# A change to a kernel

A Trainium2 kernel in raw Bass. Each change is traced through the code before it is run; then its result is given, and at the end why.

## The inputs

From the reference program:

~~~python
kernel_name = 'mk_seq_postln_d1_jaxref_r8_635b28'
~~~

The reference program's inputs, by name, type and shape:

~~~text
L0_attn_hidden_states: float32 [4, 256, 512]
L0_attn_in_proj_w: float32 [18560, 512]
L0_attn_conv_w: float32 [10240, 1, 4]
L0_attn_conv_b: float32 [10240]
L0_attn_dt_bias: float32 [128]
L0_attn_A_log: float32 [128]
L0_attn_D: float32 [128]
L0_attn_norm_w: float32 [8192]
L0_attn_out_proj_w: float32 [512, 8192]
L0_ffn_gate_wq: int32 [1376, 512]
L0_ffn_gate_scale: float32 [1376]
L0_ffn_up_wq: int32 [1376, 512]
L0_ffn_up_scale: float32 [1376]
L0_ffn_down_wq: int32 [512, 1376]
L0_ffn_down_scale: float32 [512]
~~~

## The kernel

This version passes the check below. Parts that the changes do not touch are left out, as marked.

~~~python
from contextlib import ExitStack
import numpy as np
import concourse.bass as bass
from concourse import mybir
P = 128
F32, F32R, I32 = mybir.dt.float32, mybir.dt.float32r, mybir.dt.int32
ALU = mybir.AluOpType
ACT = mybir.ActivationFunctionType
AX = mybir.AxisListType
BATCH, L, HID = 4, 256, 512
TOK = BATCH * L
NH, HD, NG, NST = 128, 64, 8, 128
DIN = NH * HD
TAPS = 4
EPS = 1e-5
KC = HID // P
TT = TOK // P
NBLK = DIN // P
GB = NBLK // NG
HALF = TOK // 2
Q = P // 2
NCH = L // Q
PAIR = 2
SC = 5 * Q
FFN = 1376
FB = -(-FFN // P)
LATE = 8
FIRST = 1
MASKED = -1.0e30
STAIR = 32
def piece(c):
    v = 0 if c in (0, 3) else 1
    n = L - c * Q
    o = 0 if c < 2 else SC - n
    return v, slice(o, o + n)
def seq_of(s):
    return 4 * s - 2
def build(nc, hid_t, hid_n, dt_pack, bc_pack, in_pack, out_pack, gu_pack, down_pack, ffn_scale,
          down_scale, causal, ident_in, out):
    g_scratch = nc.dram_tensor("g_scratch", [NG, P, 2 * PAIR * SC], F32).ap()
    cum_scratch = nc.dram_tensor("cum_scratch", [NH, BATCH, 2, 2 * SC], F32).ap()
    with ExitStack() as ctx:
        def sb(name, shape, dt=F32):
            return ctx.enter_context(nc.sbuf_tensor(name, shape, dt))
        def sem(name):
            return ctx.enter_context(nc.semaphore(name))
        x_hi = sb("x_hi", [P, KC, TOK])
        x_lo = sb("x_lo", [P, KC, TOK])
        w_raw = sb("w_raw", [P, 2, 1034])
        w_hi = sb("w_hi", [P, 2, 1024])
        w_lo = sb("w_lo", [P, 2, 1024])
        wo_raw = sb("wo_raw", [P, 2, 514])
        wo_hi = sb("wo_hi", [P, GB, HID])
# ... lines 54 to 58 left out
        g_act = work[:, (GB + 2) * TOK:(GB + 4) * TOK].rearrange("p (k t) -> p k t", k=2)
        h_sb = work[:, 0:FB * TOK].rearrange("p (k t) -> p k t", k=FB)
        g_stage = work[:, 0:2 * BATCH * SC].rearrange("p (r v c) -> p r v c", r=2, v=2 * PAIR)
        dt_relu, dt_e, dt_l, dt_t = (work[:, (3 + i) * TOK:(4 + i) * TOK] for i in range(4))
        yt_hi = sb("yt_hi", [P, 2, 4, P])
        yt_lo = sb("yt_lo", [P, 2, 4, P])
        acc = sb("acc", [P, TT, HID])
        x_raw = acc[:, :, :].rearrange("p a b -> p (a b)").rearrange("p (k t) -> p k t", k=KC)
        dt_tok = sb("dt_tok", [P, TT, NH])
        g_sb = sb("g_sb", [P, 2 * PAIR, SC])
        cum_i = sb("cum_i", [P, 2, 2, 2, SC])
        neg_cum_j = sb("neg_cum_j", [P, TT, NH])
        xc = sb("xc", [P, 2, HALF])
        xs = sb("xs", [P, 2, TT, P])
        m_sb = sb("m_sb", [P, 8, SC])
# ... lines 74 to 86 left out
        mv = sb("mv", [P, TT, 2])
        var = sb("var", [P, TT])
        std_inv = sb("std_inv", [P, TT])
        fsc = sb("fsc", [P, 2, FB])
        ip = ctx.enter_context(nc.psum_tensor("ip", [P, 2, 512], F32))
        tr = ctx.enter_context(nc.psum_tensor("tr", [P, 2, 512], F32))
        df = ctx.enter_context(nc.psum_tensor("df", [P, 2, 512], F32))
        yp = ctx.enter_context(nc.psum_tensor("yp", [P, 2, 512], F32))
        SS = 448
        x_in, c_in, acc_in, g_in = [[sem(f"x_in{c}_{q}") for q in range(2)] for c in range(KC)], sem("c_in"), sem("acc_in"), sem("g_in")
        dtp_in = sem("dtp_in")
        raw_in = [sem("raw_in_even"), sem("raw_in_odd")]
        wo_in = [sem("wo_in_even"), sem("wo_in_odd")]
        cum_in = [sem("cum_in0"), sem("cum_in1")]
        g_stored = [sem("g_stored_even"), sem("g_stored_odd")]
        cum_stored, out_stored = sem("cum_stored"), sem("out_stored")
        pool_const, stair_done, x_hi_done, x_lo_done = sem("pool_const"), sem("stair_done"), sem("x_hi_done"), sem("x_lo_done")
        w_hi_done, w_lo_done, prm_done = sem("w_hi_done"), sem("w_lo_done"), sem("prm_done")
        wo_scaled = sem("wo_scaled")
        wo_hi_done, wo_lo_done = sem("wo_hi_done"), sem("wo_lo_done")
        ip_done, ip_free = sem("ip_done"), sem("ip_free")
        dt_pool, cum_turned = sem("dt_pool"), sem("cum_turned")
        dt_act, dt_dve, dt_ready = sem("dt_act"), sem("dt_dve"), sem("dt_ready")
        tap0_done, conv_done, tanh_done, silu_done = sem("tap0_done"), sem("conv_done"), sem("tanh_done"), sem("silu_done")
        gtanh_done, bc_done = sem("gtanh_done"), sem("bc_done")
        g_mm, g_evac, g_masked = sem("g_mm"), sem("g_evac"), sem("g_masked")
        tr_done, tr_free = sem("tr_done"), sem("tr_free")
        exp_done, m_done, scan_go, diag_done = sem("exp_done"), sem("m_done"), sem("scan_go"), sem("diag_done")
        y_free, y_mul = sem("y_free"), sem("y_mul")
        yhi_done, ylo_done, yt_used = sem("yhi_done"), sem("ylo_done"), sem("yt_used")
        sq_done, red_done, ss_done, ms_done, inv_done = (sem(n) for n in ("sq_done", "red_done", "ss_done", "ms_done", "inv_done"))
        out_done, out_free = sem("out_done"), sem("out_free")
        stat_done, aggr_done, normed = sem("stat_done"), sem("aggr_done"), sem("normed")
        ln_var, ln_inv = sem("ln_var"), sem("ln_inv")
        fsc_done, dsc_in = sem("fsc_done"), sem("dsc_in")
        xt_done, xt_hi, xt_lo = sem("xt_done"), sem("xt_hi"), sem("xt_lo")
        f_raw_in, fd_raw_in = [sem("f_raw_in_even"), sem("f_raw_in_odd")], [sem("fd_raw_in_even"), sem("fd_raw_in_odd")]
        f_hi, f_lo, fd_hi, fd_lo = sem("f_hi"), sem("f_lo"), sem("fd_hi"), sem("fd_lo")
        fd_scaled = sem("fd_scaled")
        fg_done, fu_done, fg_evac, fh_done = sem("fg_done"), sem("fu_done"), sem("fg_evac"), sem("fh_done")
        h_hi, h_lo, h_used, fo_done, fo_free = (sem(n) for n in ("h_hi", "h_lo", "h_used", "fo_done", "fo_free"))
        def late_down(n):
            return x_hi[:, n - LATE, 0:HID], x_lo[:, n - LATE, 0:HID]
        def group_loop(engine):
            return nc.Fori(0, NG - 1, engines=bass.OrderedEngineSet([engine.engine]), hint_back_edge=True)
        block = ctx.enter_context(nc.Block())
        def r(ap):
            return ap.bitcast(F32R)
        def bc_bank(j):
            return (ip if j < 2 else yp)[:, j % 2, :]
        def bc_act(par):
            return x_act if par else g_act
        def by_piece(x):
            return x.rearrange("p (b c t) -> p c b t", b=PAIR, c=NCH)
        def in_pieces(x):
            return x.rearrange("p (c b t) -> p c b t", b=PAIR, c=NCH)
        def one_of_pairs(x, p):
            return x.rearrange("p (s b t) -> p b s t", b=PAIR, t=Q)[:, p]
        def xq(q):
            return xc[:, :, q * L:(q + 1) * L]
        def chunk_tile(c):
            return c // 2, 4 * (c % 2)
        @block.sync
        def _(sp):
            sp.dma_start(w_raw[:, 0, 0:HID], dt_pack[:, 0:HID]).then_inc(raw_in[0], 16)
            for q in range(2):
                o = slice(q * HALF, (q + 1) * HALF)
                for c in range(KC):
                    sp.dma_start(x_raw[:, c, o], hid_t[:, c, o]).then_inc(x_in[c][q], 16)
                if q == 0:
                    sp.dma_start(dtp[:, :], dt_pack[:, HID:HID + 2]).then_inc(dtp_in, 16)
            sp.dma_start(w_raw[:, 1, :], bc_pack[0]).then_inc(raw_in[1], 16)
            sp.dma_start(mask[:, :, :], causal).then_inc(c_in, 16)
            sp.dma_start(ident[:, :], ident_in).then_inc(c_in, 16)
            sp.dma_start(fsc[:, :, :], ffn_scale).then_inc(c_in, 16)
            def raw_free(s):
                sp.wait_ge(w_lo_done, s - 1)
                sp.wait_ge(prm_done, s - 1)
            def load_bc(s, par):
                raw_free(s)
                sp.dma_start(w_raw[:, par, :], bc_pack[s - 1]).then_inc(raw_in[par], 16)
            def load_in(k, par):
                raw_free(k + 9)
                sp.dma_start(w_raw[:, par, 0:1029], in_pack[k]).then_inc(raw_in[par], 16)
            def store_g(g, par):
                sp.wait_ge(g_masked, g * 4 + 4)
                sp.dma_start(g_scratch[g], g_stage[:, par, :, :]).then_inc(g_stored[par], 16)
            load_bc(2, 0)
            sp.wait_ge(x_lo_done, 2 * KC)
            sp.dma_start(acc[:, :, :], hid_n).then_inc(acc_in, 16)
            load_bc(3, 1)
            with sp.Fori(2, 4) as pair:
                for par in range(2):
                    load_bc(pair * 2 + par, par)
                    store_g(pair * 2 + (par - 4), par)
            load_bc(8, 0)
            store_g(4, 0)
            load_in(0, 1)
            store_g(5, 1)
            load_in(1, 0)
            sp.wait_ge(g_stored[0], 16 * 3)
            sp.dma_start(g_sb[:, :, :], g_scratch[0]).then_inc(g_in, 16)
            def load_out(k, par):
                sp.wait_ge(y_free, k * 2)
                sp.wait_ge(wo_lo_done, k * 2)
                sp.dma_start(wo_raw[:, par, :], out_pack[k]).then_inc(wo_in[par], 16)
            def load_cum(k, q):
                rows = cum_scratch.rearrange("(k h) s r c -> k s r h c", h=2)[k]
                for b in range(PAIR):
                    for stair in range(2):
                        p = b * Q + stair * STAIR
                        sp.dma_start(cum_i[p:p + STAIR, q, :, :, :].rearrange("p h v c -> p h (v c)"),
                                     rows[q * PAIR + b, stair].unsqueeze(0).broadcast_to([STAIR, 2, 2 * SC])).then_inc(cum_in[q], 16)
            sp.wait_ge(stair_done, 1)
            for c in range(NCH):
                v, cols = piece(c)
                o = v * SC + cols.start
                sp.dma_start(cum_scratch[:, :, 1, o:o + STAIR],
                             red[:, 0:STAIR].unsqueeze(1).broadcast_to([P, BATCH, STAIR])).then_inc(cum_stored, 16)
            sp.dma_start(wo_raw[:, 0, :], out_pack[0]).then_inc(wo_in[0], 16)
            sp.wait_ge(dt_dve, 11)
# ... lines 208 to 220 left out
            def one(k, par, ahead=2):
                if ahead >= 2:
                    load_in(k + 2, 1 - par)
                if ahead >= 1:
                    load_out(k + 1, 1 - par)
                    for q in range(2):
                        sp.wait_ge(exp_done, k * 8 + 4 * (q + 1))
                        load_cum(k + 1, q)
# ... lines 229 to 238 left out
            def load_gu(n, par):
                if isinstance(n, int) and n < 2:
                    sp.wait_ge(w_lo_done, NBLK + 9)
                else:
                    sp.wait_ge(f_lo, n - 1)
                sp.dma_start(w_raw[:, par, 0:1024].bitcast(I32), gu_pack[n]).then_inc(f_raw_in[par], 16)
            def load_down(n, par):
                if isinstance(n, int) and n == 0:
                    sp.wait_ge(wo_lo_done, 2 + 2 * NBLK)
                    sp.wait_ge(y_free, 2 + 2 * NBLK)
                    sp.wait_ge(wo_hi_done, NBLK)
                elif isinstance(n, int) and n == 1:
                    pass
                else:
                    sp.wait_ge(fd_lo, n - 1)
                sp.dma_start(wo_raw[:, par, 0:HID].bitcast(I32), down_pack[n]).then_inc(fd_raw_in[par], 16)
# ... lines 255 to 267 left out
            def store_out(t):
                sp.wait_ge(normed, t + (TT + 1))
                sp.dma_start(out[:, t, :], acc[:, t, :]).then_inc(out_stored, 16)
# ... lines 271 to 274 left out
        def _(pool):
# ... lines 276 to 278 left out
            def split_lo(s, par, cols, taps):
                if taps:
                    pool.wait_ge(ip_free, (s - 1) * 4 - 2)
                pool.wait_ge(w_hi_done, s + 1)
                pool.tensor_tensor(r(w_lo[:, par, 0:cols]), w_raw[:, par, 0:cols], w_hi[:, par, 0:cols],
                                   ALU.subtract).then_inc(w_lo_done, 1)
                if taps:
                    pool.tensor_scalar(prm[:, par, 0:taps], w_raw[:, par, 1024:1024 + taps], 0.5, None,
                                       ALU.mult).then_inc(prm_done, 1)
            def inverse_std(n):
                t = n % TT
                pool.wait_ge(ln_var, n + 1)
                pool.tensor_tensor(std_inv[:, t:t + 1], var[:, t:t + 1], neg_half[:, t:t + 1],
                                   ALU.pow).then_inc(ln_inv, 1)
            def mask_g(g, par):
                for v in range(2 * PAIR):
                    pool.wait_ge(g_evac, g * 4 + (v + 3))
                    o = g_stage[:, par, v, :].rearrange("p (a c) -> p a c", a=5)
                    m = mask[:, v % 2, :].rearrange("p (a c) -> p a c", a=5)
                    pool.tensor_tensor(o, o, m, ALU.mult).then_inc(g_masked, 1)
# ... lines 299 to 304 left out
            pool.wait_ge(w_hi_done, 2)
            pool.tensor_tensor(r(w_lo[:, 1, :]), w_raw[:, 1, 0:1024], w_hi[:, 1, :], ALU.subtract).then_inc(w_lo_done, 1)
            pool.tensor_scalar(prm[:, 1, :], w_raw[:, 1, 1024:1034], 0.5, None, ALU.mult).then_inc(prm_done, 1)
            split_lo(2, 0, 1024, 10)
# ... lines 309 to 338 left out
            mask_g(7, 1)
            def inverse_roots(g, final=False):
                for t in range(TT):
                    pool.wait_ge(ms_done, g * TT + (t + 2))
                    pool.tensor_tensor(inv[:, t:t + 1], ms[:, t:t + 1], neg_half[:, t:t + 1],
                                       ALU.pow).then_inc(inv_done, 1)
                    if final:
                        inverse_std(t)
            def gated(k, q, par, kk, g):
                o = slice(q * HALF, (q + 1) * HALF)
                pool.wait_ge(ylo_done, g * (2 * TT) + 1)
                pool.wait_ge(ip_free, k * 4 + (37 + q))
                pool.wait_ge(y_free, k * 2 + 4)
                pool.tensor_tensor(y_sb[:, bass.ds(kk, 1), o], x_act[:, par, o].unsqueeze(1),
                                   g_act[:, par, o].unsqueeze(1), ALU.mult).then_inc(y_mul, 1)
            def one(k, par, kk, g, ahead=True):
                if ahead:
                    split_lo(k + 11, 1 - par, 1024, 5)
                pool.wait_ge(wo_hi_done, k + 1)
                pool.tensor_tensor(r(wo_lo[:, bass.ds(kk, 1), :]), wo_raw[:, par, 0:HID].unsqueeze(1),
                                   wo_hi[:, bass.ds(kk, 1), :], ALU.subtract).then_inc(wo_lo_done, 2)
                gated(k, 0, par, kk, g)
                gated(k, 1, par, kk, g)
# ... lines 362 to 377 left out
        def _(act):
# ... lines 379 to 381 left out
            act.wait_ge(raw_in[0], 16)
            act.copy(r(w_hi[:, 0, 0:HID]), w_raw[:, 0, 0:HID]).then_inc(w_hi_done, 1)
            for q in range(2):
                o = slice(q * HALF, (q + 1) * HALF)
                for c in range(KC):
                    act.wait_ge(x_in[c][q], 16)
                    act.copy(r(x_hi[:, c, o]), x_raw[:, c, o]).then_inc(x_hi_done, 1)
            def split_hi(s, par):
                act.wait_ge(raw_in[par], (s - par) * 8 + 16)
                act.wait_ge(ip_done, (s - 2) * 4 + 2)
                act.copy(r(w_hi[:, par, :]), w_raw[:, par, 0:1024]).then_inc(w_hi_done, 1)
            act.wait_ge(raw_in[1], 16)
            act.copy(r(w_hi[:, 1, :]), w_raw[:, 1, 0:1024]).then_inc(w_hi_done, 1)
            act.wait_ge(dtp_in, 16)
            act.activation(rate[:, :], dtp[:, 1:2], ACT.Exp).then_inc(dt_act, 1)
# ... lines 397 to 404 left out
            def tap0(seq, c, bank, buf, col, par):
                act.wait_ge(ip_done, seq + 1)
                if c is not None:
                    act.wait_ge(bc_done, c + 1)
                act.activation(xq(buf), bank.rearrange("p (b t) -> p b t", b=PAIR), ACT.Identity, bias=prm[:, par, col + 4:col + 5],
                               scale=prm[:, par, col + 3:col + 4]).then_inc(tap0_done, 1)
            def tanh(seq, buf, dst):
                act.wait_ge(ip_free, seq + 1)
                act.activation(in_pieces(dst), xq(buf).rearrange("p b (c t) -> p c b t", c=NCH),
                               ACT.Tanh).then_inc(tanh_done, 1)
            def stage_g(g, par, b, first=False):
                act.wait_ge(g_mm, g * 4 + (b + 1))
                if b == 0 and not first:
                    act.wait_ge(g_stored[par], (g - par) * 8)
                act.copy(g_stage[:, par, b, :], df[:, b % 2, 0:SC]).then_inc(g_evac, 1)
            def conv_bc(s, par, stage=0):
                for j in range(1, 5):
# ... lines 422 to 446 left out
            def gate_tanh(k, q, par):
                act.wait_ge(ip_done, k * 4 + (37 + q))
                act.activation(g_act[:, par, q * HALF:(q + 1) * HALF], ip[:, q, :], ACT.Tanh,
                               scale=0.5).then_inc(gtanh_done, 1)
            def x_tap0(k, q, par):
                act.wait_ge(silu_done, k * 2 + 2)
                tap0(k * 4 + (34 + q), None, ip[:, q, :], q, 0, 1 - par)
            def x_tanh(k, q, par):
                tanh(k * 4 + (34 + q), q, x_act[:, par, q * HALF:(q + 1) * HALF])
# ... lines 456 to 465 left out
            def decay(k, v, heads=(0, 1)):
                q, half = v // 2, v % 2
                act.wait_ge(cum_in[q], k * 64 + 64)
                for h in heads:
                    u, head = 2 * v + h, bass.ds(k * 2 + h, 1)
                    act.wait_ge(m_done, k * 8 + (u + 1))
                    for c in ((0, 3), (1, 2))[half]:
                        _, cols = piece(c)
                        last = act.activation(df[:, u % 2, cols], cum_i[:, q, h, half, cols], ACT.Exp,
                                              bias=neg_cum_j[:, 4 * q + c, head])
                    last.then_inc(exp_done, 1)
            def y_hi(g, c):
                t, b0 = chunk_tile(c)
                act.wait_ge(y_mul, g * (2 * GB) + (2 * (b0 + 4) + FIRST))
                act.wait_ge(yt_used if c % 2 == 0 else out_done, g * TT + (t + 1))
                act.copy(r(yt_hi[:, c % 2, :, :]), y_sb[:, b0:b0 + 4, t * P:(t + 1) * P]).then_inc(yhi_done, 1)
            def one(k, par, kk, g, ahead=2, last=False):
                nxt = 1 - par
                decay(k, 2, heads=(1,))
                decay(k, 3)
                if ahead:
                    act.wait_ge(prm_done, k + 11)
                    x_tap0(k + 1, 0, nxt)
                if last:
                    y_hi(g, 0)
                if ahead == 2:
                    split_hi(k + 11, nxt)
                act.wait_ge(wo_in[par], (k - par) * 8 + 16)
                act.activation(wo_raw[:, par, 0:HID], wo_raw[:, par, 0:HID], ACT.Copy,
                               scale=wo_raw[:, par, HID:HID + 1]).then_inc(wo_scaled, 1)
                if ahead:
                    act.wait_ge(y_mul, k * 2 + 1)
                    x_tap0(k + 1, 1, nxt)
                    x_tanh(k + 1, 0, nxt)
                act.wait_ge(wo_scaled, k + 1)
                act.wait_ge(out_done, g * TT + 1)
                act.copy(r(wo_hi[:, bass.ds(kk, 1), :]), wo_raw[:, par, 0:HID].unsqueeze(1)).then_inc(wo_hi_done, 1)
                if ahead:
                    decay(k + 1, 0, heads=(0,))
                    x_tanh(k + 1, 1, nxt)
                    decay(k + 1, 0, heads=(1,))
                    gate_tanh(k + 1, 0, nxt)
                    if not last:
                        decay(k + 1, 1)
                        decay(k + 1, 2, heads=(0,))
                    gate_tanh(k + 1, 1, nxt)
                if last:
                    y_hi(g, 1)
                    square(g, 0)
            def square(g, t):
                act.wait_ge(red_done, g * TT + (t + 1))
                act.activation(sq[:, :, :], y_sb[:, :, t * P:(t + 1) * P], ACT.Square).then_inc(sq_done, 1)
            def burst(g, final=False):
                if final:
                    gu_hi(0, 0)
                    gu_hi(1, 1)
                for t in range(TT):
                    if t + 1 < TT:
                        y_hi(g, 2 * t + 2)
                        square(g, t + 1)
                        y_hi(g, 2 * t + 3)
                    if not final and t == 2:
                        decay(g * GB + GB, 1)
                    if not final and t == 4:
                        decay(g * GB + GB, 2, heads=(0,))
                    if final and t >= 2:
                        turned_hi(t - 2)
            def gu_hi(n, par):
                act.wait_ge(f_raw_in[par], (n - par) * 8 + 16)
                if isinstance(n, int) and n < 2:
                    act.wait_ge(ip_done, seq_of(NBLK + 9))
                else:
                    act.wait_ge(fu_done, n * 2 - 2)
                act.copy(r(w_hi[:, par, :]), w_raw[:, par, 0:1024].bitcast(I32)).then_inc(f_hi, 1)
            def turned_hi(t):
                act.wait_ge(xt_done, t + 1)
                act.copy(r(x_hi[:, :, t * P:(t + 1) * P]),
                         tr[:, t % 2, :].rearrange("p (k t) -> p k t", k=KC)).then_inc(xt_hi, 1)
            act.wait_ge(g_evac, 2 + NG * BATCH)
            act.wait_ge(tr_free, 4)
            decay(0, 0)
            decay(0, 1)
            decay(0, 2, heads=(0,))
            with group_loop(act) as g:
                with act.Fori(0, GB // 2 - 1) as pair:
                    for par in range(2):
                        one(g * GB + pair * 2 + par, par, pair * 2 + par, g)
                one(g * GB + (GB - 2), 0, GB - 2, g)
                one(g * GB + (GB - 1), 1, GB - 1, g, last=True)
                burst(g)
            with act.Fori(0, GB // 2 - 1) as pair:
                for par in range(2):
                    one(pair * 2 + ((NG - 1) * GB + par), par, pair * 2 + par, NG - 1)
            one(NBLK - 2, 0, GB - 2, NG - 1, ahead=1)
            one(NBLK - 1, 1, GB - 1, NG - 1, ahead=0, last=True)
            burst(NG - 1, final=True)
            def down_hi(n, par, dst):
                act.wait_ge(fd_scaled, n + 1)
                src = wo_raw[:, par, 0:HID]
                if not isinstance(n, int):
                    src = src.unsqueeze(1)
                act.copy(r(dst), src).then_inc(fd_hi, 1)
            def gate_out(n, q):
                act.wait_ge(fg_done, n * 2 + (q + 1))
                act.wait_ge(fh_done, n * 2 + (q + 1))
                act.copy(xc[:, 0, :], ip[:, 0, :]).then_inc(fg_evac, 1)
            turned_hi(TT - 2)
            gate_out(0, 0)
            turned_hi(TT - 1)
            act.wait_ge(out_done, NG * TT + 1)
            down_hi(0, 0, wo_hi[:, 0, :])
            down_hi(1, 1, wo_hi[:, 1, :])
            gate_out(0, 1)
            with act.Fori(1, LATE // 2) as pair:
                for par in range(2):
                    n = pair * 2 + par
                    gu_hi(n, par)
                    gate_out(n - 1, 0)
                    down_hi(n, par, wo_hi[:, bass.ds(n, 1), :])
                    gate_out(n - 1, 1)
            for n in range(LATE, FB):
                gu_hi(n, n % 2)
                gate_out(n - 1, 0)
                gate_out(n - 1, 1)
            gate_out(FB - 1, 0)
            def h_split(t, c, par):
                nb = min(4, FB - 4 * c)
                if c == 1 and not (isinstance(t, int) and t == 0):
                    act.wait_ge(fo_done, t)
                elif c == 2 or not (isinstance(t, int) and t == 0):
                    act.wait_ge(h_used, t * 2 + c // 2)
                act.copy(r(yt_hi[:, par, 0:nb, :]), h_sb[:, 4 * c:4 * c + nb, bass.ts(t, P)]).then_inc(h_hi, 1)
            act.wait_ge(fh_done, 2 * LATE + 1)
            h_split(0, 0, 0)
            h_split(0, 1, 1)
            act.wait_ge(fu_done, 2 * FB - 1)
            down_hi(LATE, 0, late_down(LATE)[0])
            down_hi(LATE + 1, 1, late_down(LATE + 1)[0])
            gate_out(FB - 1, 1)
            act.wait_ge(fh_done, 2 * FB + 1)
            h_split(0, 2, 0)
            down_hi(LATE + 2, 0, late_down(LATE + 2)[0])
            for c in range(3):
                h_split(1, c, (1 + c) % 2)
            with act.Fori(1, TT // 2) as pair:
# ... lines 611 to 613 left out
        def _(dve):
# ... lines 615 to 620 left out
            dve.sem_inc(red_done, FIRST)
            dve.sem_inc(fh_done, FIRST)
            dve.sem_inc(fo_free, 1)
            dve.memset(red[:, 0:STAIR], MASKED).then_inc(stair_done, 1)
            for q in range(2):
                o = slice(q * HALF, (q + 1) * HALF)
                for c in range(KC):
                    dve.wait_ge(x_hi_done, q * KC + c + 1)
                    dve.tensor_tensor(r(x_lo[:, c, o]), x_raw[:, c, o], x_hi[:, c, o], ALU.subtract).then_inc(x_lo_done, 1)
            dve.wait_ge(dtp_in, 16)
            for q in range(2):
                dve.wait_ge(ip_done, q + 1)
                dve.wait_ge(dt_act, q + 2)
                dve.tensor_scalar(dt_relu[:, q * HALF:(q + 1) * HALF], ip[:, q, :], dtp[:, 0:1], 0.0,
                                  ALU.add, ALU.max).then_inc(ip_free, 1)
            def tap(c, s, bank, buf, col, par):
                o = xq(buf)
                i = bank.rearrange("p (b t) -> p b t", b=2)
                if s == 1:
                    dve.wait_ge(tap0_done, c + 1)
                else:
                    dve.wait_ge(conv_done, c * 2 + (s - 1))
                dve.scalar_tensor_tensor(o[:, :, s:], i[:, :, :L - s], prm[:, par, col + 3 - s:col + 4 - s],
                                         o[:, :, s:], ALU.mult,
                                         ALU.add).then_inc(conv_done if s < TAPS - 1 else ip_free, 1)
            def dt_one(j):
                if j == 0:
# ... lines 648 to 658 left out
            def reciprocal(j):
                if j == 0:
                    dve.wait_ge(dt_dve, 3)
                o = dt_t[:, j * L:(j + 1) * L]
                dve.reciprocal(o, o).then_inc(dt_dve, 1)
            def conv_bc(s, par, ones_at=False, reciprocals=()):
                for j in range(4):
                    tap(s * 4 + (j - 4), 1, bc_bank(j), j % 2, 5 * (j // 2), par)
                    for back in (2, 3):
                        tap(s * 4 + (j - 4), back, bc_bank(j), j % 2, 5 * (j // 2), par)
                    if ones_at:
                        dt_one(j)
                    if j % 2 == 1 and reciprocals:
                        reciprocal(reciprocals[j // 2])
# ... lines 673 to 690 left out
            def x_tap(k, q, s, par):
                tap(k * 2 + (32 + q), s, ip[:, q, :], q, 0, 1 - par)
            def x_silu(k, p, par):
                x = one_of_pairs(x_act[:, par, :], p)
                dve.wait_ge(tanh_done, k * 2 + 2)
                dve.scalar_tensor_tensor(x, x, 1.0, xc[:, p, :].rearrange("p (s t) -> p s t", t=Q), ALU.add,
                                         ALU.mult).then_inc(silu_done, 1)
            def gate(k, q, par):
                dve.wait_ge(gtanh_done, k * 2 + (q + 1))
                o = g_act[:, par, q * HALF:(q + 1) * HALF]
                dve.scalar_tensor_tensor(o, o, 1.0, ip[:, q, :], ALU.add, ALU.mult).then_inc(ip_free, 1)
            def x_times_dt(k, q, par):
                dve.wait_ge(tr_done, k * 2 + (5 + q))
                o = xs[:, par, 4 * q:4 * q + 4, :].rearrange("p t (h d) -> p t h d", h=2)
                i = tr[:, q, :].rearrange("p (t h d) -> p t h d", t=4, h=2)
                d = dt_tok[:, 4 * q:4 * q + 4, bass.ds(k * 2, 2)].unsqueeze(3).broadcast_to([P, 4, 2, HD])
                dve.tensor_tensor(o, i, d, ALU.mult).then_inc(tr_free, 1)
# ... lines 708 to 726 left out
            def score(k, b, h):
                u = 2 * b + h
                if h == 0:
                    dve.wait_ge(diag_done, k * 4 + (b + 1))
                dve.wait_ge(exp_done, k * 8 + (u + 1))
                dve.scalar_tensor_tensor(m_sb[:, u, :], df[:, u % 2, 0:SC], 1.0, g_sb[:, b, :],
                                         ALU.min, ALU.mult).then_inc(m_done, 1)
            def y_skip(k, p, par):
                x = one_of_pairs(x_act[:, par, :], p)
                dve.wait_ge(diag_done, k * 4 + 8)
                dve.scalar_tensor_tensor(x, x, wo_raw[:, par, HID + 1:HID + 2],
                                         yp[:, p, :].rearrange("p (s t) -> p s t", t=Q),
                                         ALU.mult, ALU.add).then_inc(y_free, 1)
            def rest(g, c):
                t, b0 = chunk_tile(c)
                dve.wait_ge(yhi_done, g * (2 * TT) + (c + 1))
                dve.tensor_tensor(r(yt_lo[:, c % 2, :, :]), y_sb[:, b0:b0 + 4, t * P:(t + 1) * P],
                                  yt_hi[:, c % 2, :, :], ALU.subtract).then_inc(ylo_done, 1)
            def one(k, par, g, ahead=True, last=False):
                nxt = 1 - par
                score(k, 2, 1)
                x_times_dt(k, 0, par)
                score(k, 3, 0)
                x_times_dt(k, 1, par)
                score(k, 3, 1)
                if ahead:
                    for q in range(2):
                        for s in range(1, TAPS):
                            x_tap(k + 1, q, s, nxt)
                if last and not ahead:
                    rest(g, 0)
                dve.wait_ge(wo_in[par], (k - par) * 8 + 16)
                y_skip(k, 0, par)
                if last and ahead:
                    rest(g, 0)
                if ahead:
                    x_silu(k + 1, 0, nxt)
                    x_silu(k + 1, 1, nxt)
                y_skip(k, 1, par)
                if ahead:
                    if not last:
                        score(k + 1, 0, 0)
                    gate(k + 1, 0, nxt)
                    if not last:
                        score(k + 1, 0, 1)
                        score(k + 1, 1, 0)
                        score(k + 1, 1, 1)
                        score(k + 1, 2, 0)
                    gate(k + 1, 1, nxt)
                if last:
                    rest(g, 1)
            def burst(g, final=False):
                def sum_squares(t):
                    dve.wait_ge(sq_done, g * TT + (t + 1))
                    dve.wait_ge(ss_done, g * TT + (t + 1))
                    dve.tensor_reduce(red[:, :], sq[:, :, :].rearrange("p k t -> p t k"), AX.X,
                                      ALU.add).then_inc(red_done, 1)
                sum_squares(0)
                if final:
                    gu_lo(0, 0)
                    gu_lo(1, 1)
                for t in range(TT):
                    if t + 1 < TT:
                        rest(g, 2 * t + 2)
                    dve.wait_ge(ss_done, g * TT + (t + 2))
                    dve.tensor_scalar(ms[:, t:t + 1], yp[:, 0, SS + t:SS + t + 1], 1.0 / (GB * P), 4 * EPS,
                                      ALU.mult, ALU.add).then_inc(ms_done, 1)
                    if t + 1 < TT:
                        rest(g, 2 * t + 3)
                        sum_squares(t + 1)
                    dve.wait_ge(out_done, g * TT + (t + 2))
                    dve.wait_ge(inv_done, g * TT + (t + 1))
                    dve.scalar_tensor_tensor(acc[:, t, :], ip[:, t % 2, :], inv[:, t:t + 1], acc[:, t, :],
                                             ALU.mult, ALU.add).then_inc(out_free, 1)
                    if not final and t == 1:
                        dve.wait_ge(g_in, g * 16 + 32)
                        score(g * GB + GB, 0, 0)
                        score(g * GB + GB, 0, 1)
                    if not final and t == 3:
                        score(g * GB + GB, 1, 0)
                        score(g * GB + GB, 1, 1)
                    if not final and t == 5:
                        score(g * GB + GB, 2, 0)
                    if final:
                        dve.wait_ge(out_free, (NG - 1) * TT + (t + 3))
                        moments(t)
                        if t >= 2:
                            turned_lo(t - 2)
                        normalize(t)
            def moments(n):
                t = n % TT
                dve.bn_stats(stats[:, t, :], acc[:, t, :]).then_inc(stat_done, 1)
                dve.wait_ge(stat_done, n + 1)
                dve.bn_aggr(mv[:, t, :], stats[:, t, :]).then_inc(aggr_done, 1)
                dve.wait_ge(aggr_done, n + 1)
                dve.tensor_scalar(var[:, t:t + 1], mv[:, t, 1:2], EPS, None, ALU.add).then_inc(ln_var, 1)
            def normalize(n):
                t = n % TT
                dve.wait_ge(ln_inv, n + 1)
                dve.tensor_scalar(acc[:, t, :], acc[:, t, :], mv[:, t, 0:1], std_inv[:, t:t + 1], ALU.subtract,
                                  ALU.mult).then_inc(normed, 1)
            def turned_lo(t):
                dve.wait_ge(xt_hi, t + 1)
                o = slice(t * P, (t + 1) * P)
                dve.tensor_tensor(r(x_lo[:, :, o]), tr[:, t % 2, :].rearrange("p (k t) -> p k t", k=KC),
                                  x_hi[:, :, o], ALU.subtract).then_inc(xt_lo, 1)
            def gu_lo(n, par):
                dve.wait_ge(f_hi, n + 1)
                dve.tensor_tensor(r(w_lo[:, par, :]), w_raw[:, par, 0:1024].bitcast(I32), w_hi[:, par, :],
                                  ALU.subtract).then_inc(f_lo, 1)
            dve.wait_ge(acc_in, 16)
            dve.wait_ge(g_in, 16)
            for b in range(2):
                for h in range(2):
                    score(0, b, h)
            score(0, 2, 0)
            with group_loop(dve) as g:
                with dve.Fori(0, GB // 2 - 1) as pair:
                    for par in range(2):
                        one(g * GB + pair * 2 + par, par, g)
                one(g * GB + (GB - 2), 0, g)
                one(g * GB + (GB - 1), 1, g, last=True)
                burst(g)
            with dve.Fori(0, GB // 2 - 1) as pair:
                for par in range(2):
                    one(pair * 2 + ((NG - 1) * GB + par), par, NG - 1)
            one(NBLK - 2, 0, NG - 1)
            one(NBLK - 1, 1, NG - 1, ahead=False, last=True)
            burst(NG - 1, final=True)
            def down_scaled(n, par):
                dve.wait_ge(fd_raw_in[par], (n - par) * 8 + 16)
                dve.tensor_tensor(wo_raw[:, par, 0:HID], wo_raw[:, par, 0:HID].bitcast(I32), dsc,
                                  ALU.mult).then_inc(fd_scaled, 1)
            def down_lo(n, par, dst, hi):
                dve.wait_ge(fd_hi, n + 1)
                src = wo_raw[:, par, 0:HID]
                if not isinstance(n, int):
                    src = src.unsqueeze(1)
                dve.tensor_tensor(r(dst), src, hi, ALU.subtract).then_inc(fd_lo, 1)
            def times_up(n, q):
                dve.wait_ge(fg_evac, n * 2 + (q + 2))
                dve.wait_ge(fu_done, n * 2 + (q + 1))
                dve.scalar_tensor_tensor(h_sb[:, bass.ds(n, 1), q * HALF:(q + 1) * HALF], ip[:, 1, :].unsqueeze(1),
                                         fsc[:, 0, bass.ds(n, 1)], xc[:, 0, :].unsqueeze(1), ALU.mult,
                                         ALU.mult).then_inc(fh_done, 1)
            dve.wait_ge(c_in, 16 * 3)
            dve.tensor_tensor(fsc[:, 0, :], fsc[:, 0, :], fsc[:, 1, :], ALU.mult).then_inc(fsc_done, 1)
            turned_lo(TT - 2)
            dve.wait_ge(dsc_in, 16)
            down_scaled(0, 0)
            down_scaled(1, 1)
            turned_lo(TT - 1)
            down_lo(0, 0, wo_lo[:, 0, :], wo_hi[:, 0, :])
            down_lo(1, 1, wo_lo[:, 1, :], wo_hi[:, 1, :])
            dve.wait_ge(fsc_done, 1)
            times_up(0, 0)
            times_up(0, 1)
            with dve.Fori(1, LATE // 2) as pair:
                for par in range(2):
                    n = pair * 2 + par
                    gu_lo(n, par)
                    down_scaled(n, par)
                    times_up(n - 1, 0)
                    down_lo(n, par, wo_lo[:, bass.ds(n, 1), :], wo_hi[:, bass.ds(n, 1), :])
                    times_up(n - 1, 1)
            for n in range(LATE, FB):
                gu_lo(n, n % 2)
                if n < LATE + 2:
                    down_scaled(n, n % 2)
                times_up(n - 1, 0)
                times_up(n - 1, 1)
            times_up(FB - 1, 0)
            def h_rest(t, c, par):
                nb = min(4, FB - 4 * c)
                dve.wait_ge(h_hi, t * 3 + (c + 1))
                dve.tensor_tensor(r(yt_lo[:, par, 0:nb, :]), h_sb[:, 4 * c:4 * c + nb, bass.ts(t, P)],
                                  yt_hi[:, par, 0:nb, :], ALU.subtract).then_inc(h_lo, 1)
            dve.wait_ge(fh_done, 2 * LATE + 1)
            h_rest(0, 0, 0)
            h_rest(0, 1, 1)
            down_lo(LATE, 0, *late_down(LATE)[::-1])
            down_lo(LATE + 1, 1, *late_down(LATE + 1)[::-1])
            times_up(FB - 1, 1)
            dve.wait_ge(fh_done, 2 * FB + 1)
            dve.sem_inc(fo_free, 1)
            h_rest(0, 2, 0)
            down_scaled(LATE + 2, 0)
            down_lo(LATE + 2, 0, *late_down(LATE + 2)[::-1])
            for t in range(TT):
# ... lines 916 to 918 left out
                dve.wait_ge(fo_done, t + 1)
                dve.tensor_tensor(acc[:, t, :], acc[:, t, :], ip[:, t % 2, :], ALU.add).then_inc(fo_free, 1)
                if t + 1 < TT:
                    h_rest(t + 1, 2, (t + 1) % 2)
# ... lines 923 to 926 left out
        def _(pe):
# ... lines 928 to 930 left out
            pe.sem_inc(ss_done, FIRST)
            def project(par, part, q, bank, pieces=False):
                n = 0
                for c in range(KC):
                    at = part * HID + c * P
                    for w, x in ((w_hi, x_hi), (w_hi, x_lo), (w_lo, x_hi)):
                        x = x[:, c, q * HALF:(q + 1) * HALF]
                        if pieces:
                            x = by_piece(x)
                        last = pe.matmul(bank, r(w[:, par, at:at + P]), r(x),
                                         start=(n == 0), stop=(n == 3 * KC - 1))
                        n += 1
                return last
            def unit(s, par, j):
                if j == 0:
                    pe.wait_ge(w_lo_done, s + 1)
                pe.wait_ge(ip_free, s * 4 + (j - 3))
                project(par, j // 2, j % 2, ip[:, j % 2, :], pieces=(j >= 2)).then_inc(ip_done, 1)
            def bc_unit(s, par, j):
                if j == 0:
                    pe.wait_ge(w_lo_done, s + 1)
                pe.wait_ge(ip_free, s * 4 + (j - 5))
                project(par, j // 2, j % 2, bc_bank(j)).then_inc(ip_done, 1)
            for q in range(2):
                for i, (w, x) in enumerate(((w_hi, x_hi), (w_lo, x_hi), (w_hi, x_lo))):
                    for c in range(KC):
                        if i == 0:
                            pe.wait_ge(x_hi_done, q * KC + c + 1)
                        if q == 0 and i == 1 and c == 0:
                            pe.wait_ge(w_lo_done, 1)
                        if i == 2:
                            pe.wait_ge(x_lo_done, q * KC + c + 1)
                        last = pe.matmul(ip[:, q, :], r(w[:, 0, c * P:(c + 1) * P]), r(x[:, c, q * HALF:(q + 1) * HALF]),
                                         start=(i == 0 and c == 0), stop=(i == 2 and c == KC - 1))
                last.then_inc(ip_done, 1)
            pe.wait_ge(w_lo_done, 2)
            for j in range(4):
                if j < 2:
                    pe.wait_ge(ip_free, j + 1)
                project(1, j // 2, j % 2, bc_bank(j)).then_inc(ip_done, 1)
            def group_scores(g, par, b):
                if b == 0:
# ... lines 973 to 982 left out
            def step(g, par, of):
                of(g + 2, par, 0)
                of(g + 2, par, 1)
                group_scores(g, par, 0)
                of(g + 2, par, 2)
                group_scores(g, par, 1)
                of(g + 2, par, 3)
                group_scores(g, par, 2)
                group_scores(g, par, 3)
# ... lines 992 to 1015 left out
            def turn(k, q, par):
                pe.wait_ge(silu_done, k * 2 + 4)
                pe.wait_ge(tr_free, k * 2 + (3 + q))
                for t in range(4):
                    last = pe.transpose(tr[:, q, t * P:(t + 1) * P], x_act[:, par, (4 * q + t) * P:(4 * q + t + 1) * P],
                                        ident[:, :])
                last.then_inc(tr_done, 1)
            turn(0, 0, 0)
            turn(0, 1, 0)
            def scan(k, b, par):
# ... lines 1026 to 1031 left out
                for c in ((0, 3), (1, 2))[b % 2]:
                    _, cols = piece(c)
                    for h in range(2):
                        for p in range(PAIR):
                            rows = slice(p * Q, (p + 1) * Q)
                            last = pe.matmul(yp[h * HD:(h + 1) * HD, p, q * L + c * Q:(q + 1) * L],
                                             xs[rows, par, 4 * q + c, h * HD:(h + 1) * HD],
                                             m_sb[rows, 2 * b + h, cols], start=(c == 0), stop=(c == 2),
                                             skip_group_check=True)
                last.then_inc(diag_done, 1)
            def one(k, par, g, ahead=True):
                for j in range(2):
                    pe.wait_ge(out_free, g * TT + (j + 1))
                    if ahead:
                        unit(k + 10, par, j)
                pe.wait_ge(ms_done, g * TT + 1)
                for b in range(BATCH):
                    scan(k, b, par)
                if ahead:
                    for q in range(2):
                        unit(k + 10, par, 2 + q)
                    for q in range(2):
                        turn(k + 1, q, 1 - par)
            def turn_normed(t):
                pe.wait_ge(normed, t + 1)
                if t >= 2:
                    pe.wait_ge(xt_lo, t - 1)
                for c in range(KC):
                    last = pe.transpose(tr[:, t % 2, c * P:(c + 1) * P], acc[:, t, c * P:(c + 1) * P], ident[:, :])
                last.then_inc(xt_done, 1)
            def sum_row(g, t):
                pe.wait_ge(red_done, g * TT + (t + 2))
                pe.wait_ge(ms_done, g * TT + (t + 1))
                pe.matmul(yp[:, 0, SS + t:SS + t + 1], red[:, :], ones[:, 0:1], start=True,
                          stop=True).then_inc(ss_done, 1)
            def burst(g, read, final=False):
                pe.wait_ge(wo_lo_done, g * (2 * GB) + (2 * GB + 2))
                for c in range(2 * TT):
                    t, b0 = chunk_tile(c)
                    if c == 0:
                        pe.wait_ge(ip_free, read if final else read - 1)
                        pe.wait_ge(yhi_done, g * (2 * TT) + 1)
                    elif c == 2 and not final:
                        pe.wait_ge(ip_free, read)
                    if c > 0:
                        pe.wait_ge(ylo_done, g * (2 * TT) + (c + 2))
                    if c % 2 == 0 and t >= 2:
                        pe.wait_ge(out_free, g * TT + (t + 1))
                    early = final and t == TT - 1
                    if c % 2 == 1 and early:
                        sum_row(g, t)
                    parts = [(i, n) for n in range(3) for i in range(4)] if c == 0 else [(i, n) for i in range(4) for n in range(3)]
                    for i, n in parts:
                        if c == 0 and (i, n) == (0, 2):
                            pe.wait_ge(ylo_done, g * (2 * TT) + 2)
                        y, w = ((yt_hi, wo_hi), (yt_hi, wo_lo), (yt_lo, wo_hi))[n]
                        last = pe.matmul(ip[:, t % 2, :], r(y[:, c % 2, i, :]), r(w[:, b0 + i, :]),
                                         start=(c % 2 == 0 and (i, n) == (0, 0)), stop=(c % 2 == 1 and (i, n) == (3, 2)))
                    last.then_inc(yt_used if c % 2 == 0 else out_done, 1)
                    if c % 2 == 1 and not early:
                        sum_row(g, t)
                    if final and c % 2 == 1 and t >= 1:
                        turn_normed(t - 1)
            with group_loop(pe) as g:
                with pe.Fori(0, GB // 2) as pair:
                    for par in range(2):
                        one(g * GB + pair * 2 + par, par, g)
                burst(g, g * (4 * GB) + (4 * GB + 38))
            with pe.Fori(0, GB // 2 - 1) as pair:
                for par in range(2):
                    one(pair * 2 + ((NG - 1) * GB + par), par, NG - 1)
            one(NBLK - 2, 0, NG - 1)
            one(NBLK - 1, 1, NG - 1, ahead=False)
            burst(NG - 1, 34 + 4 * NBLK, final=True)
            def gate_up(n, par):
                pe.wait_ge(f_lo, n + 1)
                for q in range(2):
                    pe.wait_ge(fg_evac, n * 2 + (q + 1))
                    project(par, 0, q, ip[:, 0, :]).then_inc(fg_done, 1)
                    pe.wait_ge(fh_done, n * 2 + (q + 1))
                    project(par, 1, q, ip[:, 1, :]).then_inc(fu_done, 1)
            pe.wait_ge(f_lo, 1)
            pe.wait_ge(xt_lo, TT // 2)
            pe.wait_ge(out_free, NG * TT + 1)
            project(0, 0, 0, ip[:, 0, :]).then_inc(fg_done, 1)
            turn_normed(TT - 1)
            pe.wait_ge(out_free, NG * TT + 2)
            project(0, 1, 0, ip[:, 1, :]).then_inc(fu_done, 1)
            pe.wait_ge(xt_lo, TT)
            pe.wait_ge(fg_evac, 2)
            project(0, 0, 1, ip[:, 0, :]).then_inc(fg_done, 1)
            pe.wait_ge(fh_done, 2)
            project(0, 1, 1, ip[:, 1, :]).then_inc(fu_done, 1)
            gate_up(1, 1)
            with pe.Fori(1, FB // 2) as pair:
                for par in range(2):
                    gate_up(pair * 2 + par, par)
            gate_up(FB - 1, 0)
            pe.wait_ge(fg_evac, 2 * FB + 1)
            def down(t, half):
                pe.wait_ge(fo_free, t + 1)
                for c in range(3):
                    nb = min(4, FB - 4 * c)
                    par = (3 * half + c) % 2
                    pe.wait_ge(h_lo, t * 3 + (c + 1))
                    pe.wait_ge(fd_lo, LATE if c < 2 else FB)
                    for i in range(nb):
                        blk = 4 * c + i
                        for n in range(3):
                            y = yt_hi if n < 2 else yt_lo
                            w = (wo_lo if n == 1 else wo_hi)[:, blk, :] if blk < LATE else late_down(blk)[n % 2]
                            last = pe.matmul(ip[:, half, :], r(y[:, par, i, :]), r(w), start=(blk == 0 and n == 0),
                                             stop=(blk == FB - 1 and n == 2))
                    if c < 2:
                        last.then_inc(h_used, 1)
                last.then_inc(fo_done, 1)
            with pe.Fori(0, TT // 2) as pair:
                for half in range(2):
                    down(pair * 2 + half, half)
def kernel(**inputs):
# ... lines 1152 to 1156 left out
    hid = a["L0_attn_hidden_states"].reshape(TOK, HID)
    w = a["L0_attn_in_proj_w"].reshape(-1, P, KC, P)
    w = w.transpose(0, 3, 2, 1).reshape(-1, P, HID)
    conv = _np.concatenate([a["L0_attn_conv_w"][:, 0, :], a["L0_attn_conv_b"][:, None]], 1).reshape(-1, P, 5)
# ... lines 1161 to 1168 left out
    def padded(x):
        return _np.concatenate([x, _np.zeros((FB * P - FFN,) + x.shape[1:], x.dtype)], 0)
    def turned(x):
        return padded(x).reshape(FB, P, KC, P).transpose(0, 3, 2, 1).reshape(FB, P, HID)
    gu_pack = _np.concatenate([turned(a["L0_ffn_gate_wq"]), turned(a["L0_ffn_up_wq"])], 2)
    down_pack = padded(a["L0_ffn_down_wq"].T).reshape(FB, P, HID)
    scales = _np.stack([padded(a["L0_ffn_gate_scale"]).reshape(FB, P), padded(a["L0_ffn_up_scale"]).reshape(FB, P)])
    tri = _np.tile(_np.triu(_np.ones((Q, L), _np.float32)), (PAIR, 1))
    arrays = {
        "hid_t": hid.T.reshape(KC, P, TOK).transpose(1, 0, 2),
        "hid_n": hid.reshape(2, PAIR, NCH, Q, HID).transpose(1, 3, 0, 2, 4).reshape(P, TT, HID),
        "dt_pack": dt_pack, "bc_pack": bc_pack, "in_pack": in_pack, "out_pack": out_pack,
# ... lines 1181 to 1185 left out
    }
    nc = _bacc.Bacc("TRN2", target_bir_lowering=False, num_devices=1, dynamic_dma_scratch_size=1024)
    args = []
    for name in arrays:
        arrays[name] = _np.ascontiguousarray(arrays[name])
        args.append(nc.dram_tensor(name, arrays[name].shape, _mybir.dt.from_np(arrays[name].dtype),
                                   kind="ExternalInput").ap())
    args.append(nc.dram_tensor("out", (P, TT, HID), _mybir.dt.float32, kind="ExternalOutput").ap())
# ... lines 1194 to 1196 left out
    got = got.reshape(PAIR, Q, 2, NCH, HID).transpose(2, 0, 3, 1, 4)
    return _np.ascontiguousarray(got).reshape(BATCH, L, HID)
~~~

## The check

Each version is built for the chip and then run in the instruction-level simulator with its race detector on. The run must end, and the outputs must be finite and agree with the reference within bounds. A version can fail by a data race, a semaphore race, a deadlock, NaN or inf, wrong values, a read of memory that it has not written, or a refusal by the build. The simulator fills memory that was never written with NaN and refuses most reads of bytes that still belong to an earlier tile.

## Change 1, to the kernel above

~~~diff
--- before.py
+++ after.py
@@ -144,6 +144,8 @@
             return x.rearrange("p (s b t) -> p b s t", b=PAIR, t=Q)[:, p]
         def xq(q):
             return xc[:, :, q * L:(q + 1) * L]
+        def gu_banks(n, q):
+            return ip if q == 0 or isinstance(n, int) and n == 0 else yp
         def chunk_tile(c):
             return c // 2, 4 * (c % 2)
         @block.sync
@@ -568,7 +570,7 @@
             def gate_out(n, q):
                 act.wait_ge(fg_done, n * 2 + (q + 1))
                 act.wait_ge(fh_done, n * 2 + (q + 1))
-                act.copy(xc[:, 0, :], ip[:, 0, :]).then_inc(fg_evac, 1)
+                act.copy(xc[:, 0, :], gu_banks(n, q)[:, 0, :]).then_inc(fg_evac, 1)
             turned_hi(TT - 2)
             gate_out(0, 0)
             turned_hi(TT - 1)
@@ -866,7 +868,7 @@
             def times_up(n, q):
                 dve.wait_ge(fg_evac, n * 2 + (q + 2))
                 dve.wait_ge(fu_done, n * 2 + (q + 1))
-                dve.scalar_tensor_tensor(h_sb[:, bass.ds(n, 1), q * HALF:(q + 1) * HALF], ip[:, 1, :].unsqueeze(1),
+                dve.scalar_tensor_tensor(h_sb[:, bass.ds(n, 1), q * HALF:(q + 1) * HALF], gu_banks(n, q)[:, 1, :].unsqueeze(1),
                                          fsc[:, 0, bass.ds(n, 1)], xc[:, 0, :].unsqueeze(1), ALU.mult,
                                          ALU.mult).then_inc(fh_done, 1)
             dve.wait_ge(c_in, 16 * 3)
@@ -1103,13 +1105,28 @@
             one(NBLK - 2, 0, NG - 1)
             one(NBLK - 1, 1, NG - 1, ahead=False)
             burst(NG - 1, 34 + 4 * NBLK, final=True)
+            def project_two(par, q, banks):
+                top, low = slice(0, Q), slice(Q, P)
+                n = 0
+                for c in range(KC):
+                    for w, x in ((w_hi, x_hi), (w_hi, x_lo), (w_lo, x_hi)):
+                        for part, rows in ((0, top), (1, low), (0, low), (1, top)):
+                            at = part * HID + c * P
+                            last = pe.matmul(banks[:, part, :], r(w[rows, par, at:at + P]),
+                                             r(x[rows, c, q * HALF:(q + 1) * HALF]),
+                                             start=(n == 0 and rows == (top, low)[part]),
+                                             stop=(n == 3 * KC - 1 and rows == (low, top)[part]),
+                                             skip_group_check=True)
+                            if n == 3 * KC - 1 and part == 0 and rows == low:
+                                last.then_inc(fg_done, 1)
+                        n += 1
+                last.then_inc(fu_done, 1)
             def gate_up(n, par):
                 pe.wait_ge(f_lo, n + 1)
                 for q in range(2):
-                    pe.wait_ge(fg_evac, n * 2 + (q + 1))
-                    project(par, 0, q, ip[:, 0, :]).then_inc(fg_done, 1)
-                    pe.wait_ge(fh_done, n * 2 + (q + 1))
-                    project(par, 1, q, ip[:, 1, :]).then_inc(fu_done, 1)
+                    pe.wait_ge(fg_evac, 3 if isinstance(n, int) and n == 1 else n * 2 + q)
+                    pe.wait_ge(fh_done, 3 if isinstance(n, int) and n == 1 else n * 2 + q)
+                    project_two(par, q, gu_banks(n, q))
             pe.wait_ge(f_lo, 1)
             pe.wait_ge(xt_lo, TT // 2)
             pe.wait_ge(out_free, NG * TT + 1)
~~~

### Trace

1. Hunks in order.
   - `gu_banks(n, q)` returns `ip` for q == 0 or literal n == 0, otherwise `yp`.
   - `gate_out` copies bank 0 of that pair into `xc[:, 0, :]`.
   - `times_up` reads bank 1 of that pair.
   - `project_two` splits the 128-row contraction into rows 0..63 and 64..127, writes both banks of a pair, and increments `fg_done` and `fu_done`.
   - `gate_up` has new thresholds on `fg_evac` and `fh_done`, and calls `project_two`.

2. Bank choice. `q == 0 or isinstance(n, int) and n == 0` parses as q == 0 or (int and zero). FB = 11. PE runs (0,0) and (0,1) by hand on `ip`, then `gate_up(1, 1)`, loop n = 2..9, and `gate_up(10, 0)`. The ACT and DVE loops start at n = 2 and call with n-1 ≥ 1, a loop expression, giving `ip` for q=0 and `yp` for q=1. PE writes (1,0) to `ip` and (1,1) to `yp`. Writers and readers agree on (0,1) = `ip`, (1,1) = `yp` and (10,1) = `yp`.

3. Semaphore bases. `times_up` waits `fg_evac >= n*2+q+2`, and the copy of (n,q) is number 2n+q+1. So `fg_evac` must start at 1; its initial increment is not printed, but old and new waits share that base. `fh_done` gets a printed `sem_inc(fh_done, FIRST)`. After (n,q) is consumed, both counts are 2n+q+2.

4. Are the weaker waits enough?
   - (1,0) reuses `ip` after (0,1), which gives 0+1+2 = 3; the wait is 3.
   - (1,1) takes `yp`, free of FFN data; it also waits 3.
   - (2,0) reuses `ip` after (1,0), count 4; the wait is 2*2+0 = 4.
   - (2,1) follows (1,1), count 5; the wait is 5.
   - (6,0) follows (5,0), count 12; the wait is 12.
   - (10,1) follows (9,1), count 21; the wait is 21.

   `fg_evac` protects bank 0 and `fh_done` bank 1 with the same numbers. Each reused bank has been read before it is overwritten.

5. Could the first write to `yp` at (1,1) meet an older reader? The last readers are `y_skip` and the `ms` tensor_scalar on `yp[:, 0, SS+t]`. The `ms` result passes through `ms_done`, Pool and `inv_done` to the DVE addition that increments `out_free`. PE has waited for `out_free` up to `NG * TT + 2`, and the later `fh_done` 3 follows DVE's in-order work after all eight `inv_done` waits. `y_skip` is ordered through `y_free`, the gated product, and the final burst. Old `yp` readers are closed.

6. Are weights or activations overwritten early? `gu_hi(n)` waits `fu_done >= 2n-2`. For n = 2 that is 2, both passes of block 0; for n = 10 it is 18, all of block 8. `fu_done` sits on the last matmul of `project_two`, and the Trainium skill (TensorE) states that matmuls start and complete in program order, so it covers every earlier read. `late_down` overwrites columns 0:512 of `x_hi` and `x_lo` only after `fu_done >= 21`, so (10,0) is complete. The unfinished (10,1) reads columns 512:1024. No overlap.

7. Can the engines lock?
   - `gate_up(1)` needs `gate_out(0,1)` and `times_up(0,1)`, both before the ACT and DVE loops.
   - ACT in trip n = 2 needs `fu_done` 2 and then `fg_done` 3, which PE supplies from (1,0).
   - PE (2,0) needs `f_lo` 3 and `fg_evac` 4; neither needs (2,0) itself.
   - At the end, ACT passes `gate_out(10,0)` and waits `fu_done` 21; PE can finish (10,0) with counts 20.
   - (10,1) needs counts 21, already produced by block 9. `gate_out(10,1)` then gives 23 for `fg_evac >= 2*FB+1`.

   There is no cycle.

8. `down` now follows a last `ip` use at (10,0). It waits `fg_evac` 23; half 1 also needs `fo_free` 2. DVE adds an increment after `fh_done` 23, beyond `times_up(10,1)`. Both `ip` banks are free.

9. Arithmetic and flags. Each of four chunks gives three products, so n = 0..11. Bank 0 gets top then low; bank 1 gets low then top. `start` falls on (0,top) and (1,low) at n = 0, the first write to each bank. `stop` falls on (0,low) and (1,top) at n = 11. Each bank sums 12 × 2 half contractions, equal to 12 full ones apart from fp32 order. Slice equality is ordinary Python. `fg_done` is attached to the final (0,low), so ACT reads bank 0 while (1,top) writes bank 1.

10. Operand legality. `w[rows, par, at:at+P]` and `x[rows, c, ...]` start at partition 0 or 64 together, stationary width is 128, moving width 512, output one 2 KiB bank. The fp32r operands come from rounded copies already written through `r()`. Growth in SBUF or PSUM is zero.

11. Do different row tiles collide in one bank? The Trainium skill on PSUM warns that two TensorE writes from different row tiles into one bank × quadrant collide when simultaneous, and that software must keep them apart. The sequence is bank 0/top, bank 1/low, bank 0/low, bank 1/top. Bank 0/low shares its row group with the preceding bank 1/low and must stream behind it. By the completion order in step 6, bank 0/top finishes no later than bank 1/low. Likewise bank 1/top follows bank 0/top on the top rows, and the next bank 0/top follows bank 1/top. The two simultaneous streams always name different banks. No semaphore states this order, so a detector that demands one for every row-tile pair would report a conflict; by queue order and row occupancy it closes.

12. Weighing. Thresholds, bank agreement, start flags and the tail all close. The riskiest new access is the `banks[:, part, :]` write from the other row half; the tuple `((0, top), (1, low), (0, low), (1, top))` closes it by alternating banks. The forecast is a pass, with a data race through a bank conflict as the main remaining risk.

Verdict before the run: it passes the check (chance of passing: 60 in 100).

### Result

The version failed with a data race.

~~~text
PsumBankConflict: PSUM bank conflict (core 0): PE WRITE(ip) and the earlier PE WRITE(ip) both use PSUM bank 0, partitions 0-31, and nothing orders them: the earlier instruction is PE instruction #7865 and engine PE is only synchronized with PE instructions through #7864. PSUM collision: two Tensor Engine matmuls from different row tiles (stationary operands at SBUF partitions 0 and 64, tiling mode 64x128) write the same PSUM bank quadrant (partitions 0-127 and 0-127) without ordering. The PE array runs different row tiles of one tiling mode concurrently; on trn2 this is NRT error 1004 (PSUM_COLLISION) at 4 or more fp32 columns per matmul and silently wrong sums at 1-2 columns.
Prior Instruction I-6815 :  PE Matmult wait:S[fh_done]>=3 out=[dt.float32@ip_set:[[1024, 128], [1, 512]]] in=[dt.float32r@x_hi_set:[[4096, 64], [1, 512]], dt.float32r@w_hi_set+1024:[[2048, 64], [1, 128]]] start_tensor_calc=True stop_tensor_calc=False tile_size=(64, 128) tile_position=(0, 0) 
Current Instruction I-6817 :  PE Matmult out=[dt.float32@ip_set:[[1024, 128], [1, 512]]] in=[dt.float32r@x_hi_set+262144:[[4096, 64], [1, 512]], dt.float32r@w_hi_set+132096:[[2048, 64], [1, 128]]] start_tensor_calc=False stop_tensor_calc=False tile_size=(64, 128) tile_position=(64, 0) 
~~~

## Trying a fix

Step 11 raises this hazard but dismisses it. I-6815, with the wait `fh_done` >= 3, is the first `(0, top)` matmul of `gate_up(1, 1)`: rows 0..63 into bank 0 of `ip`. I-6817 is `(0, low)`: x offset 262144 = 64*4096, w offset 132096 = 64*2048 + 1024, rows 64..127, same bank. Only I-6816 lies between, and PE has synchronized through #7864, one short of the earlier #7865. Program order and row occupancy do not keep two row tiles apart in a bank. The tuple in `project_two` sets this off; bank 1 has the same slip, and so does every next chunk. A repair needs a completed-matmul wait at each switch of rows. Running all products of one pairing before swapping leaves one switch per bank, so one semaphore wait serves both.

~~~diff
--- before.py
+++ after.py
@@ -124,4 +124,5 @@
         f_hi, f_lo, fd_hi, fd_lo = sem("f_hi"), sem("f_lo"), sem("fd_hi"), sem("fd_lo")
         fd_scaled = sem("fd_scaled")
+        half_done = sem("half_done")
         fg_done, fu_done, fg_evac, fh_done = sem("fg_done"), sem("fu_done"), sem("fg_evac"), sem("fh_done")
         h_hi, h_lo, h_used, fo_done, fo_free = (sem(n) for n in ("h_hi", "h_lo", "h_used", "fo_done", "fo_free"))
@@ -1106,20 +1107,23 @@
             one(NBLK - 1, 1, NG - 1, ahead=False)
             burst(NG - 1, 34 + 4 * NBLK, final=True)
-            def project_two(par, q, banks):
+            def project_two(n, par, q, banks):
                 top, low = slice(0, Q), slice(Q, P)
-                n = 0
-                for c in range(KC):
-                    for w, x in ((w_hi, x_hi), (w_hi, x_lo), (w_lo, x_hi)):
-                        for part, rows in ((0, top), (1, low), (0, low), (1, top)):
-                            at = part * HID + c * P
-                            last = pe.matmul(banks[:, part, :], r(w[rows, par, at:at + P]),
-                                             r(x[rows, c, q * HALF:(q + 1) * HALF]),
-                                             start=(n == 0 and rows == (top, low)[part]),
-                                             stop=(n == 3 * KC - 1 and rows == (low, top)[part]),
-                                             skip_group_check=True)
-                            if n == 3 * KC - 1 and part == 0 and rows == low:
-                                last.then_inc(fg_done, 1)
-                        n += 1
-                last.then_inc(fu_done, 1)
+                for phase, halves in enumerate(((top, low), (low, top))):
+                    if phase == 1:
+                        pe.wait_ge(half_done, n * 2 + (q - 1))
+                    i = 0
+                    for c in range(KC):
+                        for w, x in ((w_hi, x_hi), (w_hi, x_lo), (w_lo, x_hi)):
+                            for part, rows in enumerate(halves):
+                                at = part * HID + c * P
+                                last = pe.matmul(banks[:, part, :], r(w[rows, par, at:at + P]),
+                                                 r(x[rows, c, q * HALF:(q + 1) * HALF]),
+                                                 start=(phase == 0 and i == 0),
+                                                 stop=(phase == 1 and i == 3 * KC - 1),
+                                                 skip_group_check=True)
+                                if phase == 1 and i == 3 * KC - 1 and part == 0:
+                                    last.then_inc(fg_done, 1)
+                            i += 1
+                    last.then_inc(half_done if phase == 0 else fu_done, 1)
             def gate_up(n, par):
                 pe.wait_ge(f_lo, n + 1)
@@ -1127,5 +1131,5 @@
                     pe.wait_ge(fg_evac, 3 if isinstance(n, int) and n == 1 else n * 2 + q)
                     pe.wait_ge(fh_done, 3 if isinstance(n, int) and n == 1 else n * 2 + q)
-                    project_two(par, q, gu_banks(n, q))
+                    project_two(n, par, q, gu_banks(n, q))
             pe.wait_ge(f_lo, 1)
             pe.wait_ge(xt_lo, TT // 2)
~~~

Within a phase each bank takes one row tile. At the swap PE waits for the last matmul of the first phase, and matmuls complete in order, so both banks are settled. The call for (n, q) is number 2n+q-1, from 1 at (1,0) to 20 at (10,1), matching the wait. The next use of a bank follows its readers. Flags still open and close each bank once. The risk is one more semaphore and faults in later, untested yp use or the tail. Chance of passing: 85 in 100.

The patched version passed the check.

The patch cures the fault: the check passes with every row switch within a bank behind a completed-matmul wait, though the patched version was not run on a chip. Two sentences before the patch are too strong: that program order and row occupancy do not keep the row tiles apart is shown for the checker only, and a wait is not the only repair, since a separate bank for each row tile would also keep them apart. Paired row halves in different banks and the use of `yp` remain. Given up is any overlap across the swap, once per call, and the alternation of row halves within a bank. No other printed place shows the slip; `scan` gives each row half its own bank.

## Why change 1 failed

The deciding rule is on the Trainium skill's PSUM page: different row tiles may not write one bank at the same time, and software must synchronize them. Before the change, `project` used all 128 rows for each matmul, so the `ip` banks of the gate and up passes met no second row tile.

On a chip, overlap gives error 1004 at 4 or more columns, and these matmuls have 512. Whether this alternation with one matmul between really overlaps is not run, and neither skill page settles it, so harm is possible but unproven.

The trace in hindsight. Step 11 found the place and the right rule, then closed it wrongly. It says bank 0/low "must stream behind" bank 1/low, and concludes that simultaneous streams "always name different banks". Completion order only says that the earlier matmul ends no later. It does not say that the later one starts after that end, and the Trainium skill's TensorE page describes row tiles running concurrently, with starts about 4 ns apart. Nor is streaming behind a matmul the same as starting after it completes: that page lets one matmul's drain overlap the next one's fill. Row occupancy was used as a substitute for a semaphore.

The step even noted "No semaphore states this order" and that a detector could demand one, yet step 12 forecast a pass and repeated the error by saying that the tuple closes the risk "by alternating banks".

The printed code gave a contrast: `scan` uses `rows = slice(p * Q, (p + 1) * Q)` with bank `p` of `yp`, so within it each row half writes only its own bank. `project_two` was the change that crossed them. The recounts in steps 3, 4, 6 and 7 hold, and the new `gu_banks` choices and their waits stay in the patched version.

To carry over. When a contraction is split into row tiles, list for each PSUM bank and 32-partition quadrant which row tiles write it. Where two of one tiling mode do, give each its own bank or put a semaphore wait on completion or an explicit drain between them, because alternating banks or in-order matmul completion is not that ordering for the checker.
